# A change to a kernel

A Trainium2 kernel in raw Bass. Each change is traced through the code before it is run; then its result is given, and at the end why.

## The inputs

From the reference program:

~~~python
kernel_name = 'mk_conv_attn_hybrid_d4_conv_nhwc256_r2_5c16b1'
~~~

The reference program's inputs, by name, type and shape:

~~~text
x: float32 [1, 32, 32, 128]
L0_conv_qkv_w: float32 [384, 128]
L0_conv_qkv_b: float32 [384]
L0_conv_proj_w: float32 [128, 128]
L0_conv_proj_b: float32 [128]
L0_conv_rpb: float32 [8, 13, 13]
L1_conv_wq_proj: float32 [128, 128]
L1_conv_bq_proj: float32 [128]
L1_conv_wk_proj: float32 [128, 128]
L1_conv_bk_proj: float32 [128]
L1_conv_wv_proj: float32 [128, 128]
L1_conv_bv_proj: float32 [128]
L1_conv_wq_a: float32 [128, 128]
L1_conv_bq_a: float32 [128]
L1_conv_wk_a: float32 [128, 128]
L1_conv_bk_a: float32 [128]
L1_conv_wv_a: float32 [128, 128]
L1_conv_bv_a: float32 [128]
L1_conv_wo_a: float32 [128, 128]
L1_conv_bo_a: float32 [128]
L1_conv_conv_w: float32 [5, 5, 128, 128]
L1_conv_conv_b: float32 [128]
L1_conv_ln1_g: float32 [128]
L1_conv_ln1_b: float32 [128]
L1_conv_ln2_g: float32 [128]
L1_conv_ln2_b: float32 [128]
L2_attn_Wqkv: float32 [128, 384]
L2_attn_Wproj: float32 [128, 128]
L2_attn_bproj: float32 [128]
L2_ffn_Wr: float32 [128, 8]
L2_ffn_br: float32 [8]
L2_ffn_ln_g: float32 [8, 128]
L2_ffn_ln_b: float32 [8, 128]
L2_ffn_W1: float32 [8, 128, 512]
L2_ffn_b1: float32 [8, 512]
L2_ffn_W2: float32 [8, 512, 128]
L2_ffn_b2: float32 [8, 128]
L3_attn_W_q: float32 [128, 64]
L3_attn_W_k: float32 [128, 64]
L3_attn_W_v: float32 [128, 64]
L3_attn_W_o: float32 [64, 128]
L3_attn_b_o: float32 [128]
L3_ffn_gate_w: float32 [128, 8]
L3_ffn_gate_b: float32 [8]
L3_ffn_w1: float32 [8, 128, 512]
L3_ffn_b1: float32 [8, 512]
L3_ffn_w2: float32 [8, 512, 128]
L3_ffn_b2: float32 [8, 128]
~~~

## The kernel

This version passes the check below. Parts that the changes do not touch are left out, as marked.

~~~python
from contextlib import ExitStack
import concourse.bass as bass
from concourse import mybir
P = 128
IMG = 32
T = IMG * IMG // P
N = T * P
HALF = 512
F32 = mybir.dt.float32
F32R = mybir.dt.float32r
U32 = mybir.dt.uint32
U8 = mybir.dt.uint8
ALU = mybir.AluOpType
ACT = mybir.ActivationFunctionType
AX = mybir.AxisListType
# ... lines 16 to 28 left out
K_COPIES, Q_COPIES = 4, 3
# ... lines 30 to 36 left out
U = 64
E = 8
FH = 512
FC = FH // P
CAP = -(-5 * N // (4 * E))
# ... lines 42 to 47 stand in the diff
    return (m % every == every - 1) if every > 0 else (m % -every != -every - 1)
def act_copies(n, every):
    return n // every if every > 0 else n - n // -every
VEC = {}
# ... lines 52 to 55 left out
    VEC[_name] = (sum(c for _, c in VEC.values()), _cols)
NVEC = sum(c for _, c in VEC.values())
ROWVEC = ["L0_conv_v_b", "L1_conv_bv_a", "L1_conv_bo_a", "L1_conv_ln1_g", "L1_conv_ln1_b", "L1_conv_ln2_g",
          "L1_conv_ln2_b", "L2_attn_bproj", "L3_attn_b_o"]
NROW = len(ROWVEC) * P + 2 * E
PASSES = ((0, 0), (0, 1), (1, 0))
# ... lines 62 to 72 stand in the diff
    "pool_made": [("kvpad_zero", 1), ("xb2_ready", 2),
                  ("xb3_ready", 2)],
# ... lines 75 to 90 left out
    "turned_output": [("n0_oT", T), ("n1_oT", T), ("n2_oT", T), ("n3_oT", 4)],
    "projected_ps": [("n0_proj", T), ("n1_proj", T), ("n2_proj", T), ("n3_proj", T)],
# ... lines 93 to 99 stand in the diff
for _suffix in ("q_ps", "k_ps", "v_ps", "q", "k", "v"):
    KINDS["attention_" + _suffix] = [(f"{x}_{_suffix}", 2) for x in ("n2", "n3")]
KINDS["attention_tps"] = [("na_tps", 2), ("nc_tps", 2)]
KINDS["attention_T"] = [("na_T", 2), ("nc_T", 2)]
PLACE = {name: (kind, sum(c for _, c in names[:i])) for kind, names in KINDS.items() for i, (name, _) in enumerate(names)}
# ... lines 105 to 111 left out
def build(nc, A, out):
    with ExitStack() as ctx:
# ... lines 114 to 116 left out
        def sb(name, shape, dt=F32):
            return ctx.enter_context(nc.sbuf_tensor(name, shape, dt))
        sems = {}
        def S(name):
            name = PLACE.get(name, (name, 0))[0]
            if name not in sems:
                sems[name] = ctx.enter_context(nc.semaphore(name))
            return sems[name]
        def at(name, k):
            return S(name), PLACE.get(name, (name, 0))[1] + k
        ps = ctx.enter_context(nc.psum_tensor("ps", [P, 8, HALF], F32))
        ident = sb("ident", [P, P])
        ones = sb("ones", [P, P])
        upper = sb("upper", [P, P])
# ... lines 131 to 140 left out
        tril8 = sb("tril8", [P, E, E])
# ... lines 142 to 144 left out
        vcols = first[:, 4 * P:4 * P + NVEC]
        rows = sb("rows", [P, NROW])
        rrow = rows[:, len(ROWVEC) * P:NROW].rearrange("p (a e) -> p a e", a=2)
        w1 = sb("w1", [P, 7, P])
        convw_low = over("convw_low", [P, 25, P])
        convw = sb("convw", [P, 25, P])
# ... lines 151 to 156 left out
        fw1 = sb("fw1", [P, E, FH])
        convw_high = over("convw_high", [P, 25, P])
        fw2 = sb("fw2", [P, E, FC, P])
        fb2 = sb("fb2", [E, P])
# ... lines 161 to 163 left out
        cT = sb("cT", [P, N])
# ... lines 165 to 167 left out
        arena = sb("arena", [P, 9216])
        tabs_parts = over("tabs_parts", [P, 7168])
        tabs = sb("tabs", [P, 7168])
# ... lines 171 to 173 left out
        cmp_ = tabs[:, 0:HALF].rearrange("p (t i j) -> p t i j", t=T, i=E)
        cm2 = tabs[:, HALF:N].rearrange("p (t i j) -> p t i j", t=T, i=E)
        eT = tabs[:, 4 * N:5 * N]
        bK = tabs[:, 2 * N:3 * N].rearrange("p (t c) -> p t c", t=T)
        cK = tabs[:, 3 * N:4 * N].rearrange("p (t c) -> p t c", t=T)
        cwT = tabs[0:E, 4 * N:5 * N]
        kvpad = tabs[:, 5 * N:5 * N + (IMG + 4) ** 2].rearrange("p (r w) -> p r w", r=IMG + 4)
        xT = sb("xT", [P, N])
        nT = sb("nT", [P, N])
# ... lines 183 to 185 left out
        bT = sb("bT", [P, N])
# ... lines 187 to 189 left out
        oT = sb("oT", [P, N])
        aK = sb("aK", [P, T, P])
# ... lines 192 to 198 left out
        kr = sb("kr", [P, 4, N], F32R)
# ... lines 200 to 202 left out
        qr = sb("qr", [P, 2, NH8, P], F32R)
# ... lines 204 to 231 left out
        lg = sb("lg", [P, T, E])
        lm = sb("lm", [P, T])
        ex = sb("ex", [P, T, E])
        rank = sb("rank", [P, T, E])
        cw = sb("cw", [P, T, E])
        sm = sb("sm", [P, T])
        rsm = sb("rsm", [P, T])
        kept = sb("kept", [P, T, E])
# ... lines 240 to 251 stand in the diff
        placeoff = cflat[:, SLOTS + SC:SLOTS + SC + E]
        w3qk = cflat[:, 25 * P - 4 * U:25 * P].rearrange("p (a r u) -> p a r u", a=2, r=2)
        xpart = qr
        krf = kr[:, :, :].rearrange("p a n -> p (a n)")
# ... lines 256 to 274 left out
        def col(name, i=0):
            k = VEC[name][0] + i
            return vcols[:, k:k + 1]
        def halves(t):
            return t[:, 0:HALF], t[:, HALF:N]
# ... lines 280 to 287 left out
        def n0_values(t):
            vs = [vaug[:, k, :] if k < T else vedge[:, k - T, :] for k in n0_tiles(t)]
            return [v[0:n] for v, n in zip(vs, n0_counts(t))]
        def n0_counts(t):
            return [min(P, n0_w(t) - P * j) for j in range(len(n0_tiles(t)))]
# ... lines 293 to 300 stand in the diff
            else:
# ... lines 302 to 304 left out
        def _(sp):
            sp.dma_start(xT[:, :], A["xT"]).then_inc(S("x_in"), 16)
            sp.dma_start(first[:, :], A["first"]).then_inc(S("first_in"), 16)
            sp.wait_ge(*at("rpb_zero", 1))
            sp.dma_start(rpbT[0:REL, :, :], A["rpbT"]).then_inc(S("rpb_in"), 16)
            sp.dma_start(rows[:, :], A["rows"].partition_broadcast(P)).then_inc(S("row_in"), 16)
            sp.dma_start(w1[:, :, :], A["w1"]).then_inc(S("w1_in"), 16)
            sp.dma_start(convw[:, :, :], A["convw"]).then_inc(S("conv_in"), 16)
# ... lines 313 to 328 stand in the diff
            sp.wait_ge(*at("y_out", 2 * 16))
        @block.gpsimd
        def _(pool):
# ... lines 332 to 376 left out
            def copy(dst, src):
                return pool.tensor_scalar(dst, src, 1.0, 0.0, ALU.mult, ALU.add)
# ... lines 379 to 506 left out
            token_root("na", 0)
# ... lines 508 to 536 stand in the diff
            copy(onesr[:, :], ones[:, :]).then_inc(S("places_ready"), 1)
            pool.wait_ge(*at("places_ready", 4))
# ... lines 539 to 547 stand in the diff
                pool.wait_ge(*at("nc_norm", t + 4))
                link(pool.tensor_tensor(v, v, row("L3_attn_b_o").unsqueeze(1).broadcast_to([P, 4, P]), ALU.add))
                pool.tensor_tensor(v, v, bK[:, t:t + 4, :], ALU.add).then_inc(S("xb3_ready"), 1)
            for i in range(2):
                pool.wait_ge(*at("n3_k", i + 1))
                copy(halves(k_high)[i][0:U], halves(k_stack)[i][0:U].bitcast(F32)).then_inc(S("n3_k_high"), 1)
# ... lines 554 to 557 left out
            pool.tensor_tensor(xpart[:, 1, :, :], bK[:, :, :], xpart[:, 0, :, :].bitcast(F32), ALU.subtract).then_inc(S("x_low"), 1)
# ... lines 559 to 564 left out
        def _(act):
            def evac2(dst, banks, ready, done, bias=None):
                for i in range(2):
                    act.wait_ge(*at(ready, i + 1))
                    if bias is None:
                        ins = act.activation(halves(dst)[i], ps[:, banks[i], :], ACT.Copy)
                    else:
                        ins = act.activation(halves(dst)[i], ps[:, banks[i], :], ACT.Identity, bias=bias)
                    ins.then_inc(S(done), 1)
# ... lines 574 to 576 left out
            def stack_highs(name, layer):
                for u in range(16):
# ... lines 579 to 583 left out
                    act.activation(pT[:, u % 4, :].bitcast(F32R), ps[:, u % 4, :], ACT.Identity,
                                   bias=lowbias[:, layer, a, k:k + 1], scale=islow[:, low:low + 1]).then_inc(S(f"{name}_xh"), 1)
# ... lines 586 to 635 left out
            def maxima_rows(f):
                act.wait_ge(*at("n1_mr", f + 1))
                dst = q1[f // 2 % Q_COPIES][Q3:Q3 + 4, 4 * (f % 2):4 * (f % 2) + 4, :].rearrange("p (g a) n -> p g a n", a=2)
                for a in range(2):
                    act.activation(dst[:, :, a, :], ps[Q3:Q3 + 4, 2, 0:P].unsqueeze(1).broadcast_to([4, 2, P]), ACT.Copy,
                                   scale=parity[Q3:Q3 + 4, a:a + 1]).then_inc(S("n1_row"), 1)
# ... lines 642 to 657 left out
            for s in range(T + 6):
# ... lines 659 to 667 left out
                if 0 <= t < T:
                    act.wait_ge(*at("n2_pt", t + 1))
# ... lines 670 to 706 stand in the diff
                act.wait_ge(*at("n3_q_ps", i + 1))
                act.activation(halves(q_high)[i], ps[:, 2 + i, :], ACT.Copy, scale=U ** -0.5).then_inc(S("n3_q_high"), 1)
                act.wait_ge(*at("n3_k_ps", i + 1))
                act.activation(halves(k_masked)[i], ps[:, 4 + i, :], ACT.Copy, scale=neglo[:, 0:1]).then_inc(S("n3_k_masked"), 1)
# ... lines 711 to 728 left out
            turned_sums(2)
# ... lines 730 to 736 stand in the diff
                act.activation(xg[:, HALF * c:HALF * c + w], ps[:, c, 0:w], ACT.Copy).then_inc(S("m3_xg_act"), 1)
                if c == 0:
                    act.wait_ge(*at("slotrow_ps", 1))
                    act.activation(slotrow[:, :].rearrange("p (a n) -> p a n", a=2), ps[:, 6:8, :],
                                   ACT.Copy).then_inc(S("slotrow"), 1)
# ... lines 742 to 762 left out
        def _(pe):
            def mm(dst, lhsT, rhs, start=True, stop=True):
                return pe.matmul(dst, lhsT, rhs, start=start, stop=stop, skip_group_check=True)
            def warm(n, bank):
                for _ in range(n):
                    mm(ps[:, bank, 0:2 * P], w0[:, 0, :], first[:, 0:2 * P])
# ... lines 769 to 780 left out
            def tokens_to_channels(ready, banks, src, norm):
                for i in range(2):
                    pe.wait_ge(*at(norm, 4 * i + 4))
                    turn4(banks[i], [src[:, 4 * i + j, :] for j in range(4)]).then_inc(S(ready), 1)
# ... lines 785 to 1021 left out
            for s in range(T + 6):
# ... lines 1023 to 1050 left out
                if 0 <= t < T:
# ... lines 1052 to 1054 left out
                    mm(ps[:, 7, 0:P], oT[:, P * t:P * t + P], w2p[:, :]).then_inc(S("n2_proj"), 1)
            def router(pre, k, bank, src, ready, tiles):
                for t in tiles:
                    if t % 4 == 0:
                        pe.wait_ge(*at(ready, t // 4 + 1))
# ... lines 1060 to 1127 stand in the diff
            pe.wait_ge(*at("w3_twice", 1))
            for i in range(2):
                pe.wait_ge(*at("nc_T", i + 1))
                for a, name in enumerate(("n3_q_ps", "n3_k_ps")):
                    mm(ps[:, 2 + 2 * a + i, :], w3qk[:, a, :, :].rearrange("p r u -> p (r u)"), halves(nT)[i]).then_inc(S(name), 1)
# ... lines 1133 to 1233 left out
            def m3_combine(part):
                for j in range(SC):
# ... lines 1236 to 1241 left out
                    for a in range(2):
                        ins = mm(ps[:, 3 + i, :], ypart[:, a, k, :], hotT(n), start=k == 0 and a == 0, stop=k == SC - 1 and a == 1)
# ... lines 1244 to 1250 stand in the diff
                if e == 1:
                    pe.wait_ge(*at("slotrow", 1))
                if e == 3:
                    pe.wait_ge(*at("m3_xg_dve", 1))
# ... lines 1255 to 1275 left out
        def _(dve):
# ... lines 1277 to 1294 left out
            def stats_of(name, src, t):
                dve.bn_stats(st[:, NORMS.index(name) % 3, t, :], src[:, t, :]).then_inc(S(f"{name}_norm_st"), 1)
            def mean_of(name, t):
                k = NORMS.index(name) % 3
                dve.wait_ge(*at(f"{name}_norm_st", t + 1))
                dve.bn_aggr(mv[:, k, t, :], st[:, k, t, :]).then_inc(S(f"{name}_norm_mv"), 1)
                if t % 4 == 3:
                    dve.wait_ge(*at(f"{name}_norm_mv", t + 1))
                    dve.tensor_scalar(ve[:, k, t - 3:t + 1], mv[:, k, t - 3:t + 1, 1], 1e-5, None,
                                      ALU.add).then_inc(S(f"{name}_var"), 1)
# ... lines 1305 to 1315 left out
            def normalise_half(name, src, dst, i):
                for t in range(4 * i, 4 * i + 4):
                    normalise_tile(name, src, dst, t)
# ... lines 1319 to 1519 left out
            for s in range(T + 7):
# ... lines 1521 to 1543 left out
                if 0 <= t < T:
                    mean_of("nb", t)
                if s in (T + 4, T + 5):
                    for t in (2 * (s - T - 4), 2 * (s - T - 4) + 1):
                        normalise_tile("nb", aK, bK, t)
# ... lines 1549 to 1624 stand in the diff
                dve.wait_ge(*at("n3_q_high", i + 1))
                dve.scalar_tensor_tensor(halves(q_low)[i][0:U], ps[0:U, 2 + i, :], U ** -0.5,
                                         halves(q_high)[i][0:U].bitcast(F32), ALU.mult, ALU.subtract).then_inc(S("n3_q"), 1)
# ... lines 1628 to 1637 left out
            for t in range(T):
                dve.wait_ge(*at("n3_proj", t + 1))
                link(dve.reciprocal(rs[:, t % 2, 0:1], ps[:, t % 4, P:P + 1]))
                dve.scalar_tensor_tensor(aK[:, t, :], ps[:, t % 4, 0:P], rs[:, t % 2, 0:1], aK[:, t, :],
                                         ALU.mult, ALU.add).then_inc(S("n3_add"), 1)
                dve.wait_ge(*at("n3_add", t + 1))
                stats_of("nd", aK, t)
                mean_of("nd", t)
# ... lines 1646 to 1652 stand in the diff
            dve.scalar_tensor_tensor(rank[:, :, :], cw[:, :, :], 1.0, kept[:, :, :], ALU.is_lt, ALU.mult).then_inc(S("m3_hot"), 1)
            dve.wait_ge(*at("m3_hot", 1))
            link(dve.tensor_tensor(before[:, 1:T, :], rank[:, 1:T, :], rank[:, 0:T - 1, :], ALU.add))
            link(dve.tensor_copy(before[:, 0, :], rank[:, 0, :]))
            link(dve.tensor_tensor(before2[:, 2:T, :], before[:, 2:T, :], before[:, 0:T - 2, :], ALU.add))
            link(dve.tensor_copy(before2[:, 0:2, :], before[:, 0:2, :]))
            dve.tensor_tensor(before[:, 4:T, :], before2[:, 4:T, :], before2[:, 0:4, :], ALU.add).then_inc(S("m3_before"), 1)
            dve.tensor_copy(before[:, 0:4, :], before2[:, 0:4, :]).then_inc(S("m3_before"), 1)
# ... lines 1661 to 1672 left out
            dve.tensor_scalar(slot[:, :], slot[:, :], -1.0, None, ALU.add).then_inc(S("m3_slot"), 1)
# ... lines 1674 to 1677 left out
                dve.tensor_scalar(hot(t), places, slot[:, t:t + 1], None, ALU.is_equal).then_inc(S("m3_hot_ready"), 1)
            dve.wait_ge(*at("m3_gathered", T))
            dve.tensor_copy(xg[:, HALF:2 * HALF], ps[:, 1, :]).then_inc(S("m3_xg_dve"), 1)
# ... lines 1681 to 1769 left out
~~~

## The check

Each version is built for the chip and then run in the instruction-level simulator with its race detector on. The run must end, and the outputs must be finite and agree with the reference within bounds. A version can fail by a data race, a semaphore race, a deadlock, NaN or inf, wrong values, a read of memory that it has not written, or a refusal by the build. The simulator fills memory that was never written with NaN and refuses most reads of bytes that still belong to an earlier tile.

## Change 1, to the kernel above

~~~diff
--- before.py
+++ after.py
@@ -42,6 +42,10 @@
 SLOTS = E * CAP
 SC = SLOTS // P
 BIG = 3.0e38
+TOPK = 2
+NT = (TOPK * N + E * (P - 1)) // P
+XROWS = (E + 1) * N
+IN_FLIGHT = 6
 TURNS = ((0, 3), (3, 5), (5, 8), (8, 10))
 COMBINE = [(i, k) for part in range(2) for i in range(2) for k in range(SC // 2 * part, SC // 2 * (part + 1))]
 def by_act(m, every):
@@ -62,11 +66,11 @@
 NORMS = ["ln1", "ln2", "na", "nb", "nn", "nc", "nd"]
 KINDS = {
     "turned_ps": [("x1t_ps", 2), ("n1t_ps", 2), ("gt_ps", 2), ("nb_tps", 2),
-                  ("nn_tps", 2), ("nd_tps", 2)],
+                  ("nd_tps", 2)],
     "product_ps": [("kv_ps", 2), ("conv_ps", 2)],
     "values_ps": [("n0_v_ps", 3), ("l1_v_ps", 2)],
     "act_copied": [("fold_turned", 2), ("fold_made", 1), ("kv_high", 2), ("kvpad_ready", 2), ("gT_ready", 2),
-                   ("nb_T", 2), ("m2_xT", 2), ("nd_T", 2)],
+                   ("nb_T", 2), ("nd_T", 2)],
     "dve_made": [("n0_v", 3), ("loc_sum", 1), ("loc_ready", 2),
                  ("topi_ready", 1), ("l1_v", 2), ("x1_tok", 2), ("n1_tok", 2), ("g_tok", 2)],
     "normalised": [("g0_norm", 2), ("g1_norm", 2)],
@@ -93,7 +97,19 @@
     "residual_added": [("n0_add", T), ("n1_add", T), ("n2_add", T), ("n3_add", T)],
 }
 for _kind, _count in (("lg_ps", 2), ("lg", 1), ("ex", 1)):
-    KINDS["expert_" + _kind] = [(f"m2_{_kind}", _count), (f"m3_{_kind}", _count)]
+    KINDS["expert_" + _kind] = [(f"m2_{_kind}", 2 if _kind == "lg" else _count), (f"m3_{_kind}", _count)]
+for _kind, _first, _second in (("fc1", NT, 2 * E), ("fc2", NT, E), ("h", FC * NT, FC * E), ("y", NT, E)):
+    KINDS["expert_" + _kind] = [("m2_" + _kind, _first), ("m3_" + _kind, _second)]
+KINDS["constants"] = [("rpb_zero", 1), ("gavg_ready", 1), ("shift_ready", 1), ("ident_ready", 2), ("rmask_ready", 1),
+                      ("islow_ready", 1)]
+KINDS["gathered"] = [("m3_gathered", T), ("slotrow_ps", 1)]
+KINDS["hot_made"] = [("m3_hot_ready", T), ("m3_xg_dve", 1)]
+KINDS["slots_made"] = [("m3_before", 2), ("m3_slot", 1)]
+KINDS["route_ps"] = [("m2_pos", 2), ("m2_count", 1), ("m2_cwt_ps", 2), ("m2_b2_ps", 2), ("m3_pos", 1)]
+KINDS["m2_sums"] = [("m2_cw", 1), ("m2_b2", 2), ("m2_acc", T)]
+KINDS["n3_prepared"] = [("places_ready", 4), ("w3_twice", 1), ("n3_ones", 1), ("n3_k_high", 2)]
+KINDS["expert_chosen"] = [("m2_chosen", 2), ("m3_hot", 1)]
+KINDS["m2_tables"] = [("row_of", 2), ("tile_expert", 1), ("tile_row", 1), ("tile_b1", 1)]
 for _group in (("ln1", "nb", "nc", "nd"), ("ln2", "nn")):
     for _suffix, _count in (("norm", T), ("norm_st", T), ("norm_mv", T), ("var", 2), ("root", 2)):
         KINDS[f"{_group[0]}_{_suffix}_and_later"] = [(f"{x}_{_suffix}", _count) for x in _group]
@@ -240,12 +256,13 @@
         before = sb("before", [P, T, E])
         before2 = sb("before2", [P, T, E])
         lmask = sb("lmask", [P, T], U8)
+        row_of = sb("row_of", [P, TOPK, T], U32)
+        tile_expert = sb("tile_expert", [P, NT], U32)
+        tile_row = sb("tile_row", [P, NT], U32)
         nanm = sb("nanm", [P, T, P], U8)
         fills = sb("fills", [P, 1, P])
         q_high, k_stack, q_low, k_high = (kr[:, i, :] for i in range(4))
         k_masked = qr[:, :, :, :].rearrange("p b h n -> p (b h n)")
-        xpart2 = kr[:, :, :].rearrange("p (b a) n -> p b a n", b=2)
-        wpart2 = qr[:, :, :, :].rearrange("p b (a c) n -> p b a (c n)", a=2)
         cflat = convw[:, :, :].rearrange("p k c -> p (k c)")
         places = cflat[:, 0:SLOTS]
         placecol = cflat[:, SLOTS:SLOTS + SC]
@@ -293,8 +310,49 @@
         def arena_s(t):
             w = NH8 * LR * IMG
             return arena[:, w * (t % 3):w * (t % 3) + w].rearrange("p (h k) -> p h k", h=NH8)
-        def hid(e):
-            return arena[:, 4096 * (e % 2):4096 * (e % 2) + 4096].rearrange("p (c n) -> p c n", c=FC)
+        x_rows = arena[:, 0:NT * P].rearrange("p (i c) -> p i c", i=NT)
+        y_rows = arena[:, NT * P:2 * NT * P].rearrange("p (i c) -> p i c", i=NT)
+        y_back = arena[:, 2 * NT * P:2 * NT * P + TOPK * T * P].rearrange("p (r t c) -> p r t c", r=TOPK, t=T)
+        k = 2 * NT * P + TOPK * T * P
+        hid = arena[:, k:k + 2 * FC * P].rearrange("p (b c n) -> p b c n", b=2, c=FC)
+        w1_of = xT[:, :].rearrange("p (b h) -> p b h", b=2)
+        x_turned = arena[:, k + 2 * FC * P:k + (2 * FC + 2) * P].rearrange("p (b n) -> p b n", b=2)
+        mflat = convw[:, :, :].rearrange("p k c -> p (k c)")[:, SLOTS + SC + E:25 * P - 4 * U]
+        taken = []
+        def table(*shape):
+            n = 1
+            for s in shape:
+                n *= s
+            k = sum(taken)
+            taken.append(n)
+            names = "abcd"[0:len(shape)]
+            return mflat[:, k:k + n].rearrange("p (" + " ".join(names) + ") -> p " + " ".join(names),
+                                               **{x: s for x, s in zip(names, shape)})
+        blocks = table(E)
+        first_row = table(E)
+        expert_no = table(E)
+        tile_no = table(NT)
+        chosen = table(T, E)
+        half_sum = table(2, E)
+        rank_is = table(TOPK, T, E)
+        rank_no = table(TOPK)
+        row_at = table(T, E)
+        row_terms = table(TOPK, T, E)
+        weight = table(TOPK, T)
+        row_no = table(TOPK, T)
+        block_past = table(E, E)
+        tiles_of = table(E)
+        start_of = table(E)
+        row_step = table(E)
+        past = table(NT, E - 1)
+        tile_e = table(NT)
+        tile_is = table(NT, E)
+        tile_terms = tabs[:, 5 * N:5 * N + NT * FC * E].rearrange("p (i c e) -> p i c e", i=NT, c=FC)
+        tile_gain = table(NT)
+        tile_bias = table(NT)
+        tile_b1 = table(NT, FC)
+        x_dram = nc.dram_tensor("expert_rows_dram", (XROWS, P), F32, kind="Internal").ap()
+        y_dram = nc.dram_tensor("expert_out_dram", (XROWS, P), F32, kind="Internal").ap()
         def copied(eng, name, m, every):
             if by_act(m, every):
                 eng.wait_ge(*at(f"{name}_pta", act_copies(m + 1, every)))
@@ -313,16 +371,28 @@
             sp.dma_start(late[:, :], A["late"]).then_inc(S("late_in"), 16)
             sp.dma_start(w3o[0:U, 0:P], A["w3o"]).then_inc(S("w3_in"), 16)
             sp.dma_start(fb2[:, :], A["fb2"]).then_inc(S("fb2_in"), 16)
+            sp.wait_ge(*at("w3_sums", 1))
+            sp.dma_start(x_dram.rearrange("(a p) c -> p a c", p=P), fills[:, 0:1, :].broadcast_to([P, XROWS // P, P])
+                         ).then_inc(S("rows_zero"), 16)
             sp.wait_ge(*at("conv_ps", 2))
             sp.dma_start(fw2[:, :, :, :], A["m2_w2"]).then_inc(S("fw_in"), 16)
             sp.wait_ge(*at("n1_qm", T))
             sp.dma_start(fw1[:, :, :], A["m2_w1"]).then_inc(S("fw_in"), 16)
-            for e in range(E):
-                sp.wait_ge(*at("m2_w_high", e + 1))
-                sp.wait_ge(*at("m2_w_low", e + 1))
-                sp.dma_start(fw1[:, e, :], A["m3_w1"][:, e]).then_inc(S("fv_in"), 16)
-                sp.wait_ge(*at("m2_fc2", 2 * (e + 1)))
-                sp.dma_start(fw2[:, e, :, :], A["m3_w2"][:, e]).then_inc(S("fv_in"), 16)
+            def tile_row_of(i):
+                return sp.value_load(tile_row[0:1, i:i + 1], min_val=0, max_val=XROWS - P)
+            sp.wait_ge(*at("tile_row", 1))
+            sp.wait_ge(*at("rows_out", 16 * TOPK * T))
+            for i in range(NT):
+                if i >= IN_FLIGHT:
+                    sp.wait_ge(*at(f"rows_in_{i % IN_FLIGHT}", 16 * (i // IN_FLIGHT)))
+                sp.dma_start(x_rows[:, i, :], x_dram[bass.ds(tile_row_of(i), P), :]).then_inc(S(f"rows_in_{i % IN_FLIGHT}"), 16)
+            for i in range(NT):
+                r = tile_row_of(i)
+                sp.wait_ge(*at("m2_y", i + 1))
+                sp.dma_start(y_dram[bass.ds(r, P), :], y_rows[:, i, :]).then_inc(S("y_stored"), 16)
+            sp.wait_ge(*at("m2_fc2", NT))
+            sp.dma_start(fw1[:, :, :], A["m3_w1"]).then_inc(S("fv_in"), 16)
+            sp.dma_start(fw2[:, :, :, :], A["m3_w2"]).then_inc(S("fv_in"), 16)
             for i in range(2):
                 sp.wait_ge(*at(f"y_ready_{i}", 1))
                 sp.dma_start(out_v[:, 4 * i:4 * i + 4, :], aK[:, 4 * i:4 * i + 4, :]).then_inc(S("y_out"), 16)
@@ -508,29 +578,26 @@
             add_bias(0)
             for name in ("ln1", "ln2", "na"):
                 token_root(name, 1)
+            def count(dst, pattern, mult):
+                return pool.iota(dst, pattern, base=0, channel_multiplier=mult, allow_small_or_imprecise_dtypes=True)
+            link(count(blocks, [[P, E]], 0))
+            link(count(expert_no, [[1, E]], 0))
+            link(count(tile_no, [[1, NT]], 0))
+            link(count(rank_no, [[1, TOPK]], 0))
+            count(first_row, [[N, E]], 0).then_inc(S("tables_ready"), 1)
             split_heads("n2", aT, mask4, NH4, "n2_s")
-            def w_high(e):
-                if e == 0:
-                    pool.wait_ge(*at("fw_in", 32))
-                if e >= 2:
-                    pool.wait_ge(*at("m2_fc1", 8 * (e - 1)))
-                copy(wpart2[:, e % 2, 0, :], fw1[:, e, :]).then_inc(S("m2_w_high"), 1)
-            w_high(0)
-            w_high(1)
             token_roots("nb")
             token_roots("nn")
-            for e in range(E):
-                dst = (bT, cT)[e % 2]
-                if e == 0:
-                    pool.wait_ge(*at("m2_xT", 2))
-                if e >= 2:
-                    pool.wait_ge(*at("m2_x_low", e - 1))
-                pool.tensor_scalar(dst[:, :], nT[:, :], col("L2_ffn_ln_g", e), col("L2_ffn_ln_b", e),
-                                   ALU.mult, ALU.add).then_inc(S("m2_xe"), 1)
-                if 1 <= e < E - 1:
-                    w_high(e + 1)
-            def count(dst, pattern, mult):
-                return pool.iota(dst, pattern, base=0, channel_multiplier=mult, allow_small_or_imprecise_dtypes=True)
+            def send_rows(i):
+                pool.wait_ge(*at("row_of", i + 1))
+                pool.wait_ge(*at("nn_norm", 4 * i + 4))
+                for t in range(4 * i, 4 * i + 4):
+                    for r in range(TOPK):
+                        pool.indirect_dma_start(out=x_dram[:, :], out_offset=bass.IndirectOffsetOnAxis(
+                            ap=row_of[:, r, t:t + 1], axis=0), in_=cK[:, t, :], in_offset=None).then_inc(S("rows_out"), 16)
+            pool.wait_ge(*at("rows_zero", 16))
+            send_rows(0)
+            send_rows(1)
             count(places, [[1, SLOTS]], 0).then_inc(S("places_ready"), 1)
             count(placecol, [[P, SC]], 1).then_inc(S("places_ready"), 1)
             count(placeoff, [[CAP, E]], 0).then_inc(S("places_ready"), 1)
@@ -539,9 +606,21 @@
             pool.wait_ge(*at("late_in", 16))
             copy(w3qk[:, :, :, :], w3q[:, 0:2, :].unsqueeze(2).broadcast_to([P, 2, 2, U])).then_inc(S("w3_twice"), 1)
             pool.wait_ge(*at("w3_twice", 1))
-            pool.wait_ge(*at("m2_fc1", 8 * E))
             pool.memset(k_high[U:U + 1, :].bitcast(F32), 1.0).then_inc(S("n3_ones"), 1)
             pool.wait_ge(*at("n3_ones", 1))
+            pool.wait_ge(*at("tile_expert", 1))
+            pool.wait_ge(*at("fw_in", 32))
+            for i in range(NT):
+                if i >= 2:
+                    pool.wait_ge(*at("m2_fc1", i - 1))
+                e = pool.value_load(tile_expert[0:1, i:i + 1], min_val=0, max_val=E - 1)
+                pool.tensor_copy(w1_of[:, i % 2:i % 2 + 1, :], fw1[:, bass.ds(e, 1), :]).then_inc(S("w1_copied"), 1)
+            pool.wait_ge(*at("y_stored", 16 * NT))
+            for t in range(T):
+                for r in range(TOPK):
+                    pool.indirect_dma_start(out=y_back[:, r, t, :], out_offset=None, in_=y_dram[:, :],
+                                            in_offset=bass.IndirectOffsetOnAxis(ap=row_of[:, r, t:t + 1], axis=0)
+                                            ).then_inc(S(f"y_back_{t // 2}"), 16)
             token_roots("nc")
             for t in range(0, T, 4):
                 v = aK[:, t:t + 4, :]
@@ -670,37 +749,22 @@
                     if t >= 4:
                         act.wait_ge(*at("n2_pv", t - 3))
                     act.activation(pT[:, t % 4, :], ps[:, 2 + t % 2, :], ACT.Copy).then_inc(S("n2_pta"), 1)
-            def router_exp(pre):
-                act.wait_ge(*at(f"{pre}_lg", 1))
+            def router_exp(pre, parts):
+                act.wait_ge(*at(f"{pre}_lg", parts))
                 act.activation(ex[:, :, :], lg[:, :, :], ACT.Exp).then_inc(S(f"{pre}_ex"), 1)
-            def expert_layer(pre, func):
-                def x_high(e):
-                    if e >= 2:
-                        act.wait_ge(*at("m2_fc1", 8 * (e - 1)))
-                    act.activation(xpart2[:, e % 2, 0, :], nT[:, :], ACT.Identity, bias=col("L2_ffn_ln_b", e),
-                                   scale=col("L2_ffn_ln_g", e)).then_inc(S("m2_x_high"), 1)
-                act.wait_ge(*at("m2_xT", 2))
-                x_high(0)
-                x_high(1)
-                router_exp(pre)
-                for e in range(E):
-                    if 1 <= e < E - 1:
-                        x_high(e + 1)
-                    for c in range(2 * FC):
-                        act.wait_ge(*at(f"{pre}_fc1", 2 * FC * e + c + 1))
-                        if e >= 2 and c == 0:
-                            act.wait_ge(*at(f"{pre}_fc2", 2 * (e - 1)))
-                        act.activation(hid(e)[:, c // 2, HALF * (c % 2):HALF * (c % 2) + HALF], ps[:, c % 4, :], func,
-                                       bias=col("L2_ffn_b1", FC * e + c // 2)
-                                       ).then_inc(S(f"{pre}_h"), 1)
-                    if e == 0:
-                        for i in range(2):
-                            act.wait_ge(*at(f"{pre}_cwt_ps", i + 1))
-                            act.activation(cwT[:, HALF * i:HALF * i + HALF], ps[0:E, 4 + i, :],
-                                           ACT.Copy).then_inc(S(f"{pre}_cwT"), 1)
             evac2(oT, (0, 1), "nb_tps", "nb_T")
-            evac2(nT, (2, 3), "nn_tps", "m2_xT")
-            expert_layer("m2", ACT.Gelu)
+            router_exp("m2", 2)
+            for i in range(2):
+                act.wait_ge(*at("m2_cwt_ps", i + 1))
+                act.activation(cwT[:, HALF * i:HALF * i + HALF], ps[0:E, 4 + i, :], ACT.Copy).then_inc(S("m2_cwT"), 1)
+            act.wait_ge(*at("tile_b1", 1))
+            for i in range(NT):
+                act.wait_ge(*at("m2_fc1", i + 1))
+                if i >= 2:
+                    act.wait_ge(*at("m2_fc2", i - 1))
+                for c in range(FC):
+                    act.activation(hid[:, i % 2, c, :], ps[:, 2 + i % 2, P * c:P * c + P], ACT.Gelu,
+                                   bias=tile_b1[:, i, c:c + 1]).then_inc(S("m2_h"), 1)
             for i in range(2):
                 turned_half(nT, 0, "nc_tps", "nc_T", i)
             for i in range(2):
@@ -730,7 +794,7 @@
             turned_sums(3)
             evac2(nT, (0, 1), "nd_tps", "nd_T")
             act.activation(xpart[:, 0, :, :], bK[:, :, :], ACT.Copy).then_inc(S("x_high"), 1)
-            router_exp("m3")
+            router_exp("m3", 1)
             act.wait_ge(*at("m3_gathered", T))
             for c in (0, 2):
                 w = min(HALF, SLOTS - HALF * c)
@@ -1060,68 +1124,69 @@
                     ins = mm(ps[:, bank, E * t:E * t + E], src[:, P * t:P * t + P], rout[:, k, :])
                     if t % 4 == 3:
                         ins.then_inc(S(f"{pre}_lg_ps"), 1)
-            def experts(pre, x_ready, w_ready):
-                def fc2(e):
-                    w_ready(e, 1)
-                    for t in range(T):
-                        bank = 4 + 2 * (e % 2) + t // 4
-                        if t % 4 == 0:
-                            if e < 2:
-                                pe.wait_ge(*at(f"{pre}_b2", 2))
-                            else:
-                                pe.wait_ge(*at(f"{pre}_acc", T * (e - 2) + t + 4))
-                            pe.wait_ge(*at(f"{pre}_h", 2 * FC * (e + 1)))
-                        for c in range(FC):
-                            ins = mm(ps[:, bank, P * (t % 4):P * (t % 4) + P], hid(e)[:, c, P * t:P * t + P],
-                                     fw2[:, e, c, :], start=c == 0, stop=c == FC - 1)
-                        if t % 4 == 3:
-                            ins.then_inc(S(f"{pre}_fc2"), 1)
-                def second_biases():
-                    pe.wait_ge(*at("fb2_in", 16))
-                    for i in range(2):
-                        pe.wait_ge(*at(f"{pre}_cwT", i + 1))
-                        for j in range(4):
-                            t = 4 * i + j
-                            ins = mm(ps[:, 6 + i, P * j:P * j + P], cwT[:, P * t:P * t + P], fb2[:, :])
-                        ins.then_inc(S(f"{pre}_b2_ps"), 1)
-                for e in range(E):
-                    x_ready(e)
-                    w_ready(e, 0)
-                    for c in range(2 * FC):
-                        g = 2 * FC * e + c
-                        if g == 2 * FC + 4:
-                            second_biases()
-                        if g >= 4:
-                            pe.wait_ge(*at(f"{pre}_h", g - 3))
-                        for k, (a, b) in enumerate(PASSES):
-                            ins = mm(ps[:, c % 4, :], wpart2[:, e % 2, a, P * (c // 2):P * (c // 2) + P],
-                                     halves(xpart2[:, e % 2, b, :])[c % 2], start=k == 0, stop=k == 2)
-                        ins.then_inc(S(f"{pre}_fc1"), 1)
-                    if e == 0:
-                        pe.wait_ge(*at(f"{pre}_cw", 1))
-                        for i in range(2):
-                            for j in range(4):
-                                ins = pe.transpose(ps[0:E, 4 + i, P * j:P * j + P], cw[:, 4 * i + j, :], ident[:, :])
-                            ins.then_inc(S(f"{pre}_cwt_ps"), 1)
-                    if e:
-                        fc2(e - 1)
-                fc2(E - 1)
+            def m2_positions(i):
+                pe.wait_ge(*at("m2_chosen", i + 1))
+                k = 4 * i
+                mm(ps[:, 5, E * k:E * k + 4 * E], upper[:, :], chosen[:, k:k + 4, :], stop=False)
+                for d in range(1, 4):
+                    ins = mm(ps[:, 5, E * (k + d):E * k + 4 * E], ones[:, :], chosen[:, k:k + 4 - d, :], start=False, stop=False)
+                if i:
+                    ins = mm(ps[:, 5, E * k:E * k + 4 * E], ones[:, :], half_sum[:, 0:1, :].broadcast_to([P, 4, E]), start=False)
+                ins.then_inc(S("m2_pos"), 1)
             warm(2, 5)
             tokens_to_channels("nb_tps", (0, 1), bK, "nb_norm")
-            router("m2", 0, 4, oT, "nb_T", range(0, 4))
-            tokens_to_channels("nn_tps", (2, 3), cK, "nn_norm")
-            router("m2", 0, 4, oT, "nb_T", range(4, T))
-            warm(2, 5)
-            pe.wait_ge(*at("m2_xT", 2))
-            def m2_w(e, second):
-                pe.wait_ge(*at("fw_in", 32))
-            def m2_parts(e):
-                for name in ("m2_x_high", "m2_x_low", "m2_w_high", "m2_w_low"):
-                    pe.wait_ge(*at(name, e + 1))
-            experts("m2", m2_parts, m2_w)
+            for i in range(2):
+                router("m2", 0, 4, oT, "nb_T", range(4 * i, 4 * i + 4))
+            for i in range(2):
+                m2_positions(i)
+            for i in range(2):
+                ins = mm(ps[:, 6, 0:E], ones[:, :], half_sum[:, i, :], start=i == 0, stop=i == 1)
+            ins.then_inc(S("m2_count"), 1)
+            pe.wait_ge(*at("m2_cw", 1))
+            for i in range(2):
+                for j in range(4):
+                    ins = pe.transpose(ps[0:E, 4 + i, P * j:P * j + P], cw[:, 4 * i + j, :], ident[:, :])
+                ins.then_inc(S("m2_cwt_ps"), 1)
+            pe.wait_ge(*at("fb2_in", 16))
+            for i in range(2):
+                pe.wait_ge(*at("m2_cwT", i + 1))
+                for j in range(4):
+                    t = 4 * i + j
+                    ins = mm(ps[:, 6 + i, P * j:P * j + P], cwT[:, P * t:P * t + P], fb2[:, :])
+                ins.then_inc(S("m2_b2_ps"), 1)
+            pe.wait_ge(*at("fw_in", 32))
+            pe.wait_ge(*at("tile_expert", 1))
+            pe.wait_ge(*at("m2_cwT", 2))
+            e_of = {}
+            for s in range(NT + 2):
+                if s < NT:
+                    pe.wait_ge(*at(f"rows_in_{s % IN_FLIGHT}", 16 * (s // IN_FLIGHT + 1)))
+                    if s >= 2:
+                        pe.wait_ge(*at("m2_xt", s - 1))
+                    pe.transpose(ps[:, s % 2, 0:P], x_rows[:, s, :], ident[:, :]).then_inc(S("m2_xt_ps"), 1)
+                    e_of[s] = pe.value_load(tile_expert[0:1, s:s + 1], min_val=0, max_val=E - 1)
+                i = s - 1
+                if 0 <= i < NT:
+                    pe.wait_ge(*at("m2_xt", i + 1))
+                    pe.wait_ge(*at("w1_copied", i + 1))
+                    if i >= 2:
+                        pe.wait_ge(*at("m2_h", FC * (i - 1)))
+                    for c in range(FC):
+                        ins = mm(ps[:, 2 + i % 2, P * c:P * c + P], w1_of[:, i % 2, P * c:P * c + P],
+                                 x_turned[:, i % 2, :])
+                    ins.then_inc(S("m2_fc1"), 1)
+                i = s - 2
+                if 0 <= i < NT:
+                    if i >= 2:
+                        pe.wait_ge(*at("m2_y", i - 1))
+                    pe.wait_ge(*at("m2_h", FC * (i + 1)))
+                    for c in range(FC):
+                        ins = mm(ps[:, 4 + i % 2, 0:P], hid[:, i % 2, c, :], fw2[:, bass.ds(e_of[i], 1), c, :],
+                                 start=c == 0, stop=c == FC - 1)
+                    ins.then_inc(S("m2_fc2"), 1)
             pe.wait_ge(*at("w3_in", 16))
             warm(7, 3)
-            pe.wait_ge(*at("m2_acc", T * E))
+            pe.wait_ge(*at("m2_acc", T))
             channels_half("nc", 0)
             warm(4, 3)
             channels_half("nc", 1)
@@ -1244,7 +1309,7 @@
                     ins.then_inc(S("m3_combined"), 1)
                     if n == 2 * SC - 3:
                         m3_out_turn(0)
-            pe.wait_ge(*at("fv_in", 2 * 16 * E))
+            pe.wait_ge(*at("fv_in", 2 * 16))
             for e in range(E):
                 if e == 0:
                     pe.wait_ge(*at("m3_xg_act", 1))
@@ -1549,76 +1614,117 @@
                 if s == T + 6:
                     half_stats("nn", bK, 0, "nb")
             dve.wait_ge(*at("n2_add", T))
-            def over_experts(v):
-                return v.unsqueeze(2).broadcast_to([P, T, E])
-            def router_logits(pre, k, bank):
-                dve.wait_ge(*at(f"{pre}_lg_ps", 2))
-                link(dve.tensor_tensor(lg[:, :, :], ps[:, bank, 0:T * E].rearrange("p (t e) -> p t e", e=E),
-                                       rrow[:, k, :].unsqueeze(1).broadcast_to([P, T, E]), ALU.add))
-                link(dve.tensor_reduce(lm[:, :], lg[:, :, :], AX.X, ALU.max))
-                dve.tensor_tensor(lg[:, :, :], lg[:, :, :], over_experts(lm[:, :]), ALU.subtract).then_inc(S(f"{pre}_lg"), 1)
-                dve.wait_ge(*at(f"{pre}_lg", 1))
+            def over_experts(v, n=T):
+                return v.unsqueeze(2).broadcast_to([P, n, E])
+            def router_logits(pre, k, bank, t0, t1, ready):
+                n = t1 - t0
+                v = lg[:, t0:t1, :]
+                dve.wait_ge(*at(f"{pre}_lg_ps", ready))
+                link(dve.tensor_tensor(v, ps[:, bank, E * t0:E * t1].rearrange("p (t e) -> p t e", e=E),
+                                       rrow[:, k, :].unsqueeze(1).broadcast_to([P, n, E]), ALU.add))
+                link(dve.tensor_reduce(lm[:, t0:t1], v, AX.X, ALU.max))
+                dve.tensor_tensor(v, v, over_experts(lm[:, t0:t1], n), ALU.subtract).then_inc(S(f"{pre}_lg"), 1)
+                dve.wait_ge(*at(f"{pre}_lg", max(1, t0 // 4 + 1)))
             tril = tril8[:, :, :].unsqueeze(1).broadcast_to([P, T, E, E])
-            def rank_experts():
-                li = lg[:, :, :].unsqueeze(3).broadcast_to([P, T, E, E])
-                lj = lg[:, :, :].unsqueeze(2).broadcast_to([P, T, E, E])
-                link(dve.tensor_tensor(cm2, lj, li, ALU.is_equal))
-                link(dve.tensor_tensor(cm2, cm2, tril, ALU.mult))
-                link(dve.tensor_tensor(cmp_, lj, li, ALU.is_gt))
-                link(dve.tensor_tensor(cmp_, cmp_, cm2, ALU.add))
-                link(dve.tensor_reduce(rank[:, :, :], cmp_, AX.X, ALU.add))
-            def x_low(e):
-                if e >= 2:
-                    dve.wait_ge(*at("m2_fc1", 8 * (e - 1)))
-                dve.wait_ge(*at("m2_xe", e + 1))
-                dve.wait_ge(*at("m2_x_high", e + 1))
-                dve.tensor_tensor(xpart2[:, e % 2, 1, :], (bT, cT)[e % 2][:, :], xpart2[:, e % 2, 0, :].bitcast(F32),
-                                  ALU.subtract).then_inc(S("m2_x_low"), 1)
-            def w_low(e):
-                dve.wait_ge(*at("m2_w_high", e + 1))
-                dve.tensor_tensor(wpart2[:, e % 2, 1, :], fw1[:, e, :], wpart2[:, e % 2, 0, :].bitcast(F32),
-                                  ALU.subtract).then_inc(S("m2_w_low"), 1)
-            def accumulate(pre, acc):
-                for e in range(E):
-                    if e + 2 < E:
-                        x_low(e + 2)
-                        w_low(e + 2)
-                    for t in range(T):
-                        if t % 4 == 0:
-                            dve.wait_ge(*at(f"{pre}_fc2", 2 * e + t // 4 + 1))
-                        if e:
-                            dve.wait_ge(*at(f"{pre}_acc", T * (e - 1) + t + 1))
-                        dve.scalar_tensor_tensor(acc[:, t, :], ps[:, 4 + 2 * (e % 2) + t // 4, P * (t % 4):P * (t % 4) + P],
-                                                 cw[:, t, e:e + 1], acc[:, t, :],
-                                                 ALU.mult, ALU.add).then_inc(S(f"{pre}_acc"), 1)
-                        if e == E - 1 and t % 4 == 3:
-                            dve.wait_ge(*at(f"{pre}_acc", T * e + t + 1))
-                            for u in range(t - 3, t + 1):
-                                stats_of("nc", acc, u)
-                            for u in range(t - 3, t + 1):
-                                mean_of("nc", u)
+            def rank_half(i):
+                h = slice(4 * i, 4 * i + 4)
+                eq, gt = cm2[:, h], cmp_[:, h]
+                li = lg[:, h, :].unsqueeze(3).broadcast_to([P, 4, E, E])
+                lj = lg[:, h, :].unsqueeze(2).broadcast_to([P, 4, E, E])
+                link(dve.tensor_tensor(eq, lj, li, ALU.is_equal))
+                link(dve.tensor_tensor(eq, eq, tril[:, h], ALU.mult))
+                link(dve.tensor_tensor(gt, lj, li, ALU.is_gt))
+                link(dve.tensor_tensor(gt, gt, eq, ALU.add))
+                link(dve.tensor_reduce(rank[:, h, :], gt, AX.X, ALU.add))
+                link(dve.tensor_scalar(chosen[:, h, :], rank[:, h, :], float(TOPK) - 0.5, None, ALU.is_lt))
+                dve.tensor_reduce(half_sum[:, i, :], chosen[:, h, :].rearrange("p t e -> p e t"), AX.X,
+                                  ALU.add).then_inc(S("m2_chosen"), 1)
+                dve.wait_ge(*at("m2_chosen", i + 1))
+                link(dve.tensor_tensor(rank_is[:, :, h, :], rank[:, h, :].unsqueeze(1).broadcast_to([P, TOPK, 4, E]),
+                                       rank_no.unsqueeze(2).unsqueeze(3).broadcast_to([P, TOPK, 4, E]), ALU.is_equal))
+            def rows_of_half(i):
+                h = slice(4 * i, 4 * i + 4)
+                dve.wait_ge(*at("m2_pos", i + 1))
+                link(dve.scalar_tensor_tensor(row_at[:, h, :], ps[:, 5, 4 * E * i:4 * E * i + 4 * E].rearrange(
+                    "p (t e) -> p t e", e=E), -1.0, first_row.unsqueeze(1).broadcast_to([P, 4, E]), ALU.add, ALU.add))
+                link(dve.tensor_tensor(row_terms[:, :, h, :], rank_is[:, :, h, :],
+                                       row_at[:, h, :].unsqueeze(1).broadcast_to([P, TOPK, 4, E]), ALU.mult))
+                link(dve.tensor_reduce(row_no[:, :, h], row_terms[:, :, h, :], AX.X, ALU.add))
+                dve.tensor_copy(row_of[:, :, h], row_no[:, :, h]).then_inc(S("row_of"), 1)
+            def tables():
+                dve.wait_ge(*at("m2_count", 1))
+                link(dve.tensor_tensor(block_past, ps[:, 6, 0:E].unsqueeze(2).broadcast_to([P, E, E]),
+                                       blocks.unsqueeze(1).broadcast_to([P, E, E]), ALU.is_gt))
+                link(dve.tensor_reduce(tiles_of, block_past, AX.X, ALU.add))
+                link(dve.tensor_tensor(block_past, tiles_of.unsqueeze(1).broadcast_to([P, E, E]), tril8[:, :, :], ALU.mult))
+                link(dve.tensor_reduce(start_of, block_past, AX.X, ALU.add))
+                link(dve.tensor_tensor(past, tile_no.unsqueeze(2).broadcast_to([P, NT, E - 1]),
+                                       start_of[:, 1:E].unsqueeze(1).broadcast_to([P, NT, E - 1]), ALU.is_ge))
+                link(dve.tensor_reduce(tile_e, past, AX.X, ALU.add))
+                dve.tensor_copy(tile_expert[:, :], tile_e).then_inc(S("tile_expert"), 1)
+                link(dve.tensor_scalar(row_step, tiles_of, -float(P), float(N), ALU.mult, ALU.add))
+                link(dve.tensor_tensor(past, past, row_step[:, 0:E - 1].unsqueeze(1).broadcast_to([P, NT, E - 1]), ALU.mult))
+                link(dve.tensor_reduce(tile_gain, past, AX.X, ALU.add))
+                dve.scalar_tensor_tensor(tile_row[:, :], tile_no, float(P), tile_gain, ALU.mult, ALU.add).then_inc(S("tile_row"), 1)
+                dve.wait_ge(*at("tile_row", 1))
+                link(dve.tensor_tensor(tile_is, tile_e.unsqueeze(2).broadcast_to([P, NT, E]),
+                                       expert_no.unsqueeze(1).broadcast_to([P, NT, E]), ALU.is_equal))
+                for name, dst in (("L2_ffn_ln_g", tile_gain), ("L2_ffn_ln_b", tile_bias)):
+                    k = VEC[name][0]
+                    link(dve.tensor_tensor(tile_terms[:, :, 0, :], tile_is, vcols[:, k:k + E].unsqueeze(1).broadcast_to([P, NT, E]),
+                                           ALU.mult))
+                    link(dve.tensor_reduce(dst, tile_terms[:, :, 0, :], AX.X, ALU.add))
+                k = VEC["L2_ffn_b1"][0]
+                link(dve.tensor_tensor(tile_terms, tile_is.unsqueeze(2).broadcast_to([P, NT, FC, E]),
+                                       vcols[:, k:k + E * FC].rearrange("p (e c) -> p c e", c=FC).unsqueeze(1)
+                                       .broadcast_to([P, NT, FC, E]), ALU.mult))
+                dve.tensor_reduce(tile_b1, tile_terms, AX.X, ALU.add).then_inc(S("tile_b1"), 1)
             normalise_half("nb", aK, bK, 1)
+            dve.wait_ge(*at("tables_ready", 1))
+            router_logits("m2", 0, 4, 0, 4, 1)
+            rank_half(0)
             half_stats("nn", bK, 1, "nb")
-            for i in range(2):
-                normalise_half("nn", bK, cK, i)
-            w_low(0)
-            w_low(1)
-            x_low(0)
-            x_low(1)
-            router_logits("m2", 0, 4)
-            rank_experts()
+            normalise_half("nn", bK, cK, 0)
+            rows_of_half(0)
+            router_logits("m2", 0, 4, 4, T, 2)
+            rank_half(1)
+            normalise_half("nn", bK, cK, 1)
+            rows_of_half(1)
+            tables()
             dve.wait_ge(*at("m2_ex", 1))
-            link(dve.scalar_tensor_tensor(ex[:, :, :], rank[:, :, :], 2.0, ex[:, :, :], ALU.is_lt, ALU.mult))
+            link(dve.tensor_tensor(ex[:, :, :], chosen, ex[:, :, :], ALU.mult))
             link(dve.tensor_reduce(sm[:, :], ex[:, :, :], AX.X, ALU.add))
             link(dve.reciprocal(rsm[:, :], sm[:, :]))
             dve.tensor_tensor(cw[:, :, :], ex[:, :, :], over_experts(rsm[:, :]), ALU.mult).then_inc(S("m2_cw"), 1)
+            dve.wait_ge(*at("m2_cw", 1))
+            link(dve.tensor_tensor(row_terms, rank_is, cw[:, :, :].unsqueeze(1).broadcast_to([P, TOPK, T, E]), ALU.mult))
+            link(dve.tensor_reduce(weight, row_terms, AX.X, ALU.add))
             for i in range(2):
                 dve.wait_ge(*at("m2_b2_ps", i + 1))
                 v = aK[:, 4 * i:4 * i + 4, :]
                 dve.tensor_tensor(v, ps[:, 6 + i, :].rearrange("p (t c) -> p t c", t=4), v, ALU.add).then_inc(S("m2_b2"), 1)
+            for s in range(NT + 2):
+                if s < NT:
+                    dve.wait_ge(*at("m2_xt_ps", s + 1))
+                    if s >= 2:
+                        dve.wait_ge(*at("m2_fc1", s - 1))
+                    dve.tensor_scalar(x_turned[:, s % 2, :], ps[:, s % 2, 0:P], tile_gain[:, s:s + 1], tile_bias[:, s:s + 1],
+                                      ALU.mult, ALU.add).then_inc(S("m2_xt"), 1)
+                i = s - 2
+                if 0 <= i < NT:
+                    dve.wait_ge(*at("m2_fc2", i + 1))
+                    dve.tensor_copy(y_rows[:, i, :], ps[:, 4 + i % 2, 0:P]).then_inc(S("m2_y"), 1)
             dve.wait_ge(*at("m2_b2", 2))
-            accumulate("m2", aK)
-            dve.wait_ge(*at("m2_acc", T * E))
+            for t in range(T):
+                if t % 2 == 0:
+                    dve.wait_ge(*at(f"y_back_{t // 2}", 16 * 2 * TOPK))
+                link(dve.scalar_tensor_tensor(aK[:, t, :], y_back[:, 0, t, :], weight[:, 0, t:t + 1], aK[:, t, :],
+                                              ALU.mult, ALU.add))
+                dve.scalar_tensor_tensor(aK[:, t, :], y_back[:, 1, t, :], weight[:, 1, t:t + 1], aK[:, t, :],
+                                         ALU.mult, ALU.add).then_inc(S("m2_acc"), 1)
+                dve.wait_ge(*at("m2_acc", t + 1))
+                stats_of("nc", aK, t)
+                mean_of("nc", t)
             normalise_half("nc", aK, bK, 0)
             normalise_half("nc", aK, bK, 1)
             for i in range(2):
@@ -1646,7 +1752,7 @@
             dve.wait_ge(*at("n3_add", T))
             for i in range(2):
                 normalise_half("nd", aK, bK, i)
-            router_logits("m3", 1, 2)
+            router_logits("m3", 1, 2, 0, T, 2)
             link(dve.tensor_scalar(kept[:, :, :], lg[:, :, :], 0.0, None, ALU.is_ge))
             link(dve.tensor_tensor(cm2, kept[:, :, :].unsqueeze(2).broadcast_to([P, T, E, E]), tril, ALU.mult))
             link(dve.tensor_reduce(cw[:, :, :], cm2, AX.X, ALU.add))
~~~

### Trace

1. The diff in order.
   - Constants TOPK, NT, XROWS and IN_FLIGHT.
   - KINDS merges many semaphores and drops nn_tps and m2_xT.
   - New tiles row_of, tile_expert and tile_row. xpart2 and wpart2 go.
   - Views over arena (x_rows, y_rows, y_back, hid, x_turned), xT (w1_of), convw (tables) and tabs (tile_terms). Two internal DRAM tensors.
   - SP: zero fill, tile loads, tile stores, and two whole reloads for m3.
   - Pool: iotas, row scatter, w1 copies, row gather.
   - ACT: per-tile Gelu into hid. The router exp waits for a number of parts.
   - PE: positions in bank 5, counts in bank 6, tile loop on banks 0 to 5. fv_in wait becomes 32.
   - DVE: router_logits and ranking by halves, tables, tile loop, combine.

2. Space. NT = (2048 + 1016) // 128 = 23. In arena, x_rows is 0:2944, y_rows 2944:5888, y_back 5888:7936, hid 7936:8960 and x_turned 8960:9216. The arena is 9216 wide, so it fits exactly. For the tables, CAP = 160 and SLOTS = 1280, so mflat is 1298:2944, 1646 columns. The tables add to 24+23+64+16+128+2+64+128+16+16+64+24+161+23+184+23+23+92 = 1075. tile_terms ends at 5120+736 = 5856, below 7168. The growth of SBUF is row_of 64 bytes plus 92 and 92 per partition, which is small.

3. Can a row leave DRAM? `row_at` is position - 1 + 1024e, at most 8191. `tile_row` is 128i plus the sum of (1024 - 128*tiles) over the experts passed, which is 1024e + 128(i - start_e). For i = 22 and e = 7, start_7 is at least 8 when expert 7 has 8 tiles, so the row is at most 7168 + 14*128 = 8960. The limit XROWS - P is 9088. Spare tiles land in distinct rows after expert 7's own. This closes.

4. Do the tile counts come out? blocks is 0,128,...,896, and count > block sums to ceil(count/128). tril8 then gives the exclusive sum. The total is at most 23, since 2048 + 8*127 bounds the padded sum. The gain, bias and b1 selections use `VEC` column k+e and FC*e+c, as the old code did. Padding rows come from fills, whose writer is left out. Finite padding reaches no gathered row.

5. DMA ordering. `rows_out` is awaited only at 16*16 = 256, its full total. Each rows_in_k has one load in flight: load 6 waits for 16 on rows_in_0, load 22 (k = 4) for 48, and PE for tile 22 waits for 64. `y_stored` is awaited at 368, the total. y_back_k receives 4 gathers and is awaited at 64. The Trainium skill's DMA page warns that two DMAs in flight on one semaphore make intermediate counts meaningless, and here only rows_in_k is awaited at intermediate counts, with one load in flight.

6. Merged semaphores. "route_ps" is all PE: pos 1,2, count 3, cwt 4,5, b2 6,7, then m3_pos. The code issues them in that order. "m2_tables" is all DVE: row_of 1,2, tile_expert 3, tile_row 4, tile_b1 5, also in order. "m2_sums" is cw, b2, b2, acc. "n3_prepared" is all Pool and in order. m2_lg has 2 increments, m3_lg becomes 3, and router_logits("m3") waits with max(1, 1). The order behind "constants" is left out.

7. Tile loop. At s=0 PE turns tile 0 into bank 0. At s=1 it turns tile 1 into bank 1 and does fc1 of tile 0 in bank 2 after m2_xt 1. At s=2 the turn waits for m2_xt 1, fc1 of tile 1 goes to bank 3, and fc2 of tile 0 goes to bank 4 after m2_h 4. DVE at s=2 waits for m2_fc1 1 before it rewrites x_turned slot 0, and reads bank 4 after m2_fc2 1. At s=10, fc1 of tile 9 waits for m2_h 32 (tile 7 has left bank 3), and fc2 of tile 8 waits for m2_y 7 (tile 6 has left bank 4). At s=24 only fc2 of tile 22 runs, after m2_h 92 and m2_y 21. ACT slot i waits for fc2 i-1. w1_of slot i waits for fc1 i-1. No cycle shows.

8. Removed waits. Pool's `m2_fc1, 8*E` guarded kr before the k_high memset. xpart2 is gone, and Pool has passed row_of 2, which DVE raises after n2_add T, so n1's readers of kr are done. SP's reload of fw1 and fw2 waits for m2_fc2 23. That follows every w1 copy, through w1_copied and fc1, and every fw2 read.

9. Banks 5 and 6 in routing. Does `m2_positions(1)` write bank 5 while DVE reads the first half there? PE waits for m2_chosen 2, which DVE raises in rank_half(1), after rows_of_half(0) with its linked read. Its start=True clears bits and leaves the first half's data. Bank 6 counts are read in tables(), before m2_cw, and PE rewrites bank 6 only after m2_cw. Both close.

10. Bank 4 in routing. PE issues `router("m2", 0, 4, oT, "nb_T", range(4 * i, 4 * i + 4))` for i = 0 and 1. Tiles 0 to 3 write columns 0:32, and tile 3 raises m2_lg_ps to 1. PE then waits only for nb_T 2 and writes columns 32:64 of the same bank. DVE runs `router_logits("m2", 0, 4, 0, 4, 1)`: it waits for m2_lg_ps 1 and reads `ps[:, bank, E * t0:E * t1]`, bank 4 columns 0:32, on all 128 partitions. Before the change DVE waited for `{pre}_lg_ps` 2, after every router matmul.

11. Does anything order that read with tiles 4 to 7? nb_T 2 comes from ACT's evac2, which waits for nb_tps 2. PE raised that after nb_norm 8, and DVE's normalise_half("nb", ..., 1) precedes the read. None of these depends on the read. PE's first wait on DVE's routing is m2_chosen 1, in m2_positions(0), after all eight router matmuls. The read and four matmul writes therefore remain unordered. The Trainium skill's PSUM page says two engines in the same bank and quadrant collide even on disjoint columns, and that guarding must be by bank and quadrant. The columns differ but the bank and all four quadrants match, so this stays open.

12. Weighing. Arena reuse, DRAM rows, shared semaphores and the tile loop all close. The unclosed access is DVE's first-half logits read in bank 4 beside PE's second-half router writes, and it is met early in layer 2. It fails if the detector treats a bank as the unit, and would be let through if it compares bytes only. Left-out lines (fills, the order of the constants) carry a smaller doubt. The forecast is an unordered PSUM bank conflict.

Verdict before the run: it fails with a data race (chance of passing: 42 in 100).

### Result

The version failed with a data race.

~~~text
PsumBankConflict: PSUM bank conflict (core 0): DVE READ(ps) and the earlier PE WRITE(ps) both use PSUM bank 4, partitions 0-31, and nothing orders them: the earlier instruction is PE instruction #1610 and engine DVE is only synchronized with PE instructions through #1606.
Prior Instruction I-5457 :  PE Matmult out=[dt.float32@ps_set+2104:[[4096, 128], [1, 8]]] in=[dt.float32@late_set+704:[[720, 128], [1, 8]], dt.float32@oT_set+896:[[1024, 128], [1, 128]]] start_tensor_calc=True stop_tensor_calc=True tile_size=(128, 128) tile_position=(0, 0)  update:S[expert_lg_ps]++1
Current Instruction I-8726 : DVE TensorTensor wait:S[expert_lg_ps]>=1 out=[dt.float32@lg_set:[[64, 128], [1, 32]]] in=[dt.float32@ps_set+2048:[[4096, 128], [1, 32]], dt.float32@rows_set+1152:[[1168, 128], [0, 4], [1, 8]]] op=AluOpType.add  update:S[dve_chain]++1
~~~

## Trying a fix

Steps 10 and 11 found it: PE #1610, I-5457, is a second-half router matmul into bank 4, and I-8726 is DVE's first-half logits read, held only by expert_lg_ps>=1, which orders PE through #1606. The read has to wait for count 2.

~~~diff
--- before.py
+++ after.py
@@ -1682,5 +1682,5 @@
             normalise_half("nb", aK, bK, 1)
             dve.wait_ge(*at("tables_ready", 1))
-            router_logits("m2", 0, 4, 0, 4, 1)
+            router_logits("m2", 0, 4, 0, 4, 2)
             rank_half(0)
             half_stats("nn", bK, 1, "nb")
~~~

Count 2 follows all eight router matmuls, and the next PE write to bank 4 waits for m2_cw, so both sides of the read are ordered. No cycle arises: PE's second half needs nb_T 2, whose normalisation DVE has already issued. The second-half logits already wait for 2. The remaining risk is a fault further on that this one hid, in the register-indexed DMAs, the tile loop or left-out lines. Chance of passing: 66 in 100.

The patched version passed the check.

The patched version passed, so the check confirms count 2 as the release for the first-half read; it was not run on a chip. The patch cures the fault: both halves still share bank 4, but all eight router matmuls now precede the read. It gives up the overlap of first-half routing on DVE with the second-half router matmuls. Ranking and row placement stay in halves. The printed code shows no second place to mend.

## Why change 1 failed

The rule that decides the case is to guard PSUM by bank and quadrant, not by address. It stands in the message and on the Trainium skill's PSUM page. That page measured error 1004 and wrong reads for overlapping accesses at disjoint columns, so a chip is exposed whenever the two overlap in time (not run).

The trace in hindsight. Steps 10 and 11 decided it, and both hold. Recounts agree: NT 23, tables 1075 of 1646 columns, highest tile start 8960 under 9088, totals 256 and 368, and `m2_h` 92 at s=24.

The result settles the doubt in step 12: the detector takes bank and partitions as its unit, not the bytes. Step 4 on `fills` and step 6 on the order of "constants" rest on left-out lines. The patched version changes neither and passes, so no fault that this check reports came from them, though the lines stay unprinted.

Step 9's bank 5 case is closed by `m2_chosen` 2, and the patched version leaves it as it was.

To carry over. When a wait on a whole batch of matmuls is split so that a reader starts after the first part, check whether the later matmuls write the same PSUM bank and quadrant. Disjoint columns do not separate them.
